# A change to a kernel

A Trainium2 kernel in raw Bass. Each change is traced through the code before it is run; then its result is given, and at the end why.

## The inputs

From the reference program:

~~~python
kernel_name = 'mk_decoder_postln_d1_seqx_r8_991e30'
~~~

The reference program's inputs, by name, type and shape:

~~~text
x: float32 [64, 128, 128]
ctx_768: float32 [64, 77, 96]
mask_BxS2_bf1: bool [64, 77]
L0_attn_W_qkv: float32 [128, 384]
L0_attn_b_qkv: float32 [384]
L0_attn_W_proj: float32 [128, 128]
L0_attn_b_proj: float32 [128]
L0_xattn_Wq: float32 [128, 128]
L0_xattn_Wk: float32 [96, 128]
L0_xattn_Wv: float32 [96, 128]
L0_xattn_Wo: float32 [128, 128]
L0_ffn_phi_w: float32 [2048, 128]
L0_ffn_phi_b: float32 [2048]
L0_ffn_expert_w: float32 [64, 128, 128]
L0_ffn_expert_b: float32 [64, 128]
~~~

## The kernel

This version passes the check below. Parts that the changes do not touch are left out, as marked.

~~~python
from contextlib import ExitStack
import numpy as np
import concourse.bass as bass
from concourse import mybir
ALU = mybir.AluOpType
ACT = mybir.ActivationFunctionType
X = mybir.AxisListType.X
F32 = mybir.dt.float32
F32R = mybir.dt.float32r
F16 = mybir.dt.float16
BF16 = mybir.dt.bfloat16
U8 = mybir.dt.uint8
B, S, D = 64, 128, 128
# ... lines 14 to 17 left out
EXPERTS, SLOTS = 64, 32
# ... lines 19 to 32 left out
def reach(eng, sem, value):
    if not isinstance(value, int) or value > 0:
        eng.wait_ge(sem, value)
class Store:
    def __init__(self, nc, ctx, stage):
        self.nc, self.ctx, self.stage = nc, ctx, stage
    def sb(self, name, shape, dt=F32):
        return self.ctx.enter_context(self.nc.sbuf_tensor(f"{self.stage}_{name}", shape, dt))
    def ps(self, name, shape, dt=F32):
        return self.ctx.enter_context(self.nc.psum_tensor(f"{self.stage}_{name}", shape, dt))
    def sem(self, name):
        return self.ctx.enter_context(self.nc.semaphore(f"{self.stage}_{name}"))
def setup(nc, io, w):
    with ExitStack() as ctx:
        st = Store(nc, ctx, "setup")
# ... lines 48 to 56 left out
        loaded, cross_loaded, rep, folded, evac = (
            st.sem(n) for n in ("loaded", "cross_loaded", "rep", "folded", "evac"))
        block = ctx.enter_context(nc.Block())
# ... lines 60 to 62 left out
        @block.sync
        def _(sync):
            for dst, src in loads:
                sync.dma_start(dst[:], src).then_inc(loaded, 16)
            sync.dma_start(w.mask[:], io["mask"]).then_inc(w.mask_loaded, 16)
        @block.scalar
        def _(act):
            for dst, src in cross_loads:
                act.dma_start(dst[:], src).then_inc(cross_loaded, 16)
            act.wait_ge(rep, 1)
            act.activation(warm[:], ones[:, 0:1], ACT.Exp)
        @block.vector
        def _(dve):
            dve.memset(ones[:], 1.0).then_inc(rep, 1)
            dve.memset(w.neg_half[:], -0.5)
            dve.memset(w.eps[:], EPS)
            dve.wait_ge(loaded, 16 * len(loads))
            dve.wait_ge(rep, 1)
            for n, c in enumerate((0, 2)):
                dve.tensor_scalar(brep[:, n, :], ones[:], bqkv[:, c:c + 1], None, ALU.mult).then_inc(rep, 1)
            dve.tensor_copy(w.ident16[:], w.ident)
            dve.tensor_scalar(w.neg_ident[:], w.ident, -1.0, None, ALU.mult)
            dve.wait_ge(cross_loaded, 16 * len(cross_loads))
            dve.tensor_scalar(w.xqs[:], w.xq[:], SCALE, None, ALU.mult)
            dve.wait_ge(folded, 1)
            dve.tensor_copy(w.m[:], pa[:, 0:128])
            dve.tensor_copy(w.w2a[:, 0:128], pa[:, 128:256])
            dve.tensor_copy(w.cvec[:], pb[:, 0:1])
# ... lines 91 to 96 stand in the diff
            pe.wait_ge(rep, 3)
            pe.matmul(pa[:, 0:128], wT[:, 0, :], wT[:, 1, :], start=True, stop=True)
            pe.matmul(pa[:, 128:256], wT[:, 2, :], wproj[:], start=True, stop=True)
            pe.matmul(pb[:, 0:1], wT[:, 1, :], bqkv[:, 0:1], start=True, stop=True)
            pe.matmul(pb[:, 1:2], wT[:, 0, :], bqkv[:, 1:2], start=True, stop=True)
            pe.matmul(pb[:, 2:3], brep[:, 0, :], bqkv[:, 1:2], start=True, stop=True)
            pe.matmul(pb[:, 128:256], brep[:, 1, :], wproj[:], start=True, stop=False)
            pe.matmul(pb[:, 128:256], ones[0:1, :], bproj[:], start=False, stop=True).then_inc(folded, 1)
def attention(nc, io, w):
    GB = 4
    GROUPS = B // GB
    x_in = io["x"].rearrange("(q b s) d -> q s b d", q=4, s=S)
    with ExitStack() as ctx:
        st = Store(nc, ctx, "attn")
# ... lines 111 to 117 left out
        mx = st.sb("mx", [128, GB])
# ... lines 119 to 125 left out
        mv = [st.sb(f"mv{i}", [128, GB, 2]) for i in range(2)]
        veps = st.sb("veps", [128, GB])
        rstd = [st.sb(f"rstd{i}", [128, GB]) for i in range(2)]
# ... lines 129 to 133 left out
        xT_loaded = [st.sem("xT_loaded0"), st.sem("xT_loaded1")]
        x_loaded = [st.sem(f"x_loaded{q}") for q in range(4)]
        (u_made, v_made, s_made, uT_ready, v_ready, rb_ready, a_ready, f_ready, p_ready, pT_made, pT_ready,
         o_made, mv_ready, rstd_ready, shift_ready, x1_ready, x1T_made, x1T_kept, low_ready, band_done, f2_done,
         mx_done, y_chain, pool_chain) = (
            st.sem(n) for n in ("u_made", "v_made", "s_made", "uT_ready", "v_ready", "rb_ready", "a_ready",
# ... lines 140 to 146 stand in the diff
        def groups(k, lag):
            return [k - lag] if 0 <= k - lag < GROUPS else []
        STEPS = range(GROUPS + 5)
        @block.gpsimd
        def _(pool):
# ... lines 152 to 157 stand in the diff
                    pool.tensor_tensor(band[4][:], band[1][:], band[2][:], ALU.add).then_inc(low_ready, 1)
                for g in groups(k, 3):
                    pool.wait_ge(mv_ready, g + 1)
                    pool.tensor_tensor(veps[:], mv[g % 2][:, :, 1], w.eps[:, 0:GB], ALU.add).then_inc(pool_chain, 1)
                    pool.wait_ge(pool_chain, g + 1)
                    reach(pool, x1_ready, g - 1)
                    pool.tensor_tensor(rstd[g % 2][:], veps[:], w.neg_half[:, 0:GB], ALU.pow).then_inc(rstd_ready, 1)
        @block.sync
        def _(sync):
            for g in range(GROUPS):
                reach(sync, s_made, g - 1)
                sync.dma_start(xTg[g % 2][:], io["xT"][:, residual(g)]).then_inc(xT_loaded[g % 2], 16)
                if g == 1:
                    sync.wait_ge(fill_made, 1)
                    sync.dma_start(w.fill_by_batch, w.fills[:]).then_inc(w.fill_stored, 16)
            for r in range(3):
                sync.dma_start(w.cg[r][:], io["ctxT"][:, r * 2 * JP:(r + 1) * 2 * JP]).then_inc(w.c_loaded[r], 16)
        @block.tensor
        def _(pe):
# ... lines 177 to 217 left out
        def _(act):
            for k in STEPS:
# ... lines 220 to 229 left out
                for g in groups(k, 2):
                    act.wait_ge(pT_made, g + 1)
                    reach(act, o_made, g - 1)
                    act.copy(pT[g % 2][:], psT[:]).then_inc(pT_ready, 1)
                for g in groups(k, 5):
                    act.wait_ge(x1T_made, g + 1)
                    act.copy(w.x1T[:, residual(g)], psX[:]).then_inc(x1T_kept, 1)
# ... lines 237 to 254 left out
        def _(dve):
            dve.wait_ge(w.mask_loaded, 16)
            dve.memset(w.fills[:, J:JP], -FILL)
            dve.tensor_scalar(w.fills[:, 0:J], w.mask[:], 1.0, FILL, ALU.subtract, ALU.mult).then_inc(fill_made, 1)
            for k in STEPS:
                for g in groups(k, 1):
# ... lines 261 to 265 left out
                    dve.tensor_scalar(band[2][:], av, T_01, -0.4, ALU.is_lt, ALU.mult).then_inc(band_done, 1)
                for g in groups(k, 0):
                    dve.wait_ge(v_made, g + 1)
                    reach(dve, a_ready, g)
                    dve.tensor_scalar(rb[:].rearrange("p (i b) -> p i b", i=2), V[:, :, :, 128], w.beta[:], SCALE,
                                      ALU.add, ALU.mult).then_inc(rb_ready, 1)
# ... lines 272 to 275 left out
                for g in groups(k, 3):
# ... lines 277 to 298 left out
                    ins.then_inc(mv_ready, 1)
                for g in groups(k, 1):
# ... lines 301 to 308 left out
                    dve.tensor_tensor(f2[g % 2][:], band[5][:], av, ALU.mult).then_inc(f2_done, 1)
# ... lines 310 to 312 left out
                for g in groups(k, 3):
                    dve.wait_ge(rstd_ready, g + 1)
                    reach(dve, x1_ready, g - 1)
                    dve.scalar_tensor_tensor(out=shift[g % 2][:], in0=mv[g % 2][:, :, 0], scalar=-1.0,
                                             in1=rstd[g % 2][:], op0=ALU.mult, op1=ALU.mult).then_inc(shift_ready, 1)
                for g in groups(k, 1):
                    dve.wait_ge(mx_done, g + 1)
                    dve.tensor_scalar(nb[g % 2][:], mx[:], -0.5, None, ALU.mult).then_inc(f_ready, 1)
def attend_context(nc, io, w):
# ... lines 322 to 324 left out
    with ExitStack() as ctx:
        st = Store(nc, ctx, "cross")
# ... lines 327 to 332 left out
        mx = [st.sb(f"mx{i}", [128, 128], F32R) for i in range(2)]
# ... lines 334 to 336 left out
        rs = st.sb("rs", [128, 128])
        oT = [st.sb(f"oT{i}", [128, 128]) for i in range(2)]
        y = [st.sb(f"y{i}", [128, 128]) for i in range(2)]
        stats = st.sb("stats", [128, 6])
# ... lines 341 to 347 stand in the diff
        psP = banks[0:J]
        psW = banks[:].rearrange("d i q t -> d (i q t)")
        psO = st.ps("O", [128, 2, 128])
        psM = st.ps("M", [128, 512])
        QUERY, KEY = slice(0, 256), slice(256, WIDE)
        stored = st.sem("stored")
        packed = [st.sem("packed0"), st.sem("packed1")]
        qk_made, high_ready, low_ready, kd_ready, v_made, vd_ready = (
            st.sem(n) for n in ("qk_made", "high_ready", "low_ready", "kd_ready", "v_made", "vd_ready"))
# ... lines 357 to 364 stand in the diff
        block = ctx.enter_context(nc.Block())
        PACKS = 6 * 16
        STEPS = range(-4, B + 4)
        def is_batch(n):
            return 0 <= n < B
# ... lines 370 to 375 left out
        def tokens(n):
            return slice(n * 128, n * 128 + 128)
        @block.sync
        def _(sync):
            def load_context(r):
                sync.wait_ge(v_made, r - 2)
                sync.dma_start(cg[r % 3][:], io["ctxT"][:, r * 2 * JP:(r + 1) * 2 * JP]).then_inc(c_loaded[r % 3], 16)
            sync.wait_ge(pack_set, 2)
            sync.wait_ge(w.fill_stored, 16)
            for r in range(PAIRS):
                if 3 <= r + 1 < PAIRS:
                    load_context(r + 1)
                if r == 4:
                    sync.dma_start(w.phi[:], io["phi"].rearrange("(c r) d -> r c d", r=128)).then_inc(w.phi_loaded, 16)
                    sync.dma_start(w.bias[:], io["phi_b"]).then_inc(w.phi_loaded, 16)
                sync.wait_ge(low_ready, r + 1)
                sync.dma_start(halves[r % 2].rearrange("h p c -> p h c"), qk[:].bitcast(F32))\
                    .then_inc(stored, 16)
                sync.wait_ge(stored, 16 * (r + 1))
                reach(sync, t_made, 2 * r - 2)
                own = pack[r % 2][:].bitcast(F32)
                fill = w.fill[r:r + 1].unsqueeze(1).to_broadcast([4, 4, 2 * JP])
                sync.dma_start(own[3:128:32, :, KEY], fill).then_inc(packed[r % 2], 16)
                high, low = (halves[r % 2, i].rearrange("(e q) c -> e q c", q=4) for i in range(2))
                for j, cols, src in ((0, slice(0, WIDE), high), (1, QUERY, low), (1, KEY, high), (2, QUERY, high),
                                     (2, KEY, low)):
                    sync.dma_start(own[j:128:4, :, cols], src[:, :, cols]).then_inc(packed[r % 2], 16)
        @block.tensor
        def _(pe):
            held = []
            def take_bank(reader, count):
                for sem, value in held:
                    pe.wait_ge(sem, value)
                held[:] = [(reader, count)]
            def queries_keys(r):
                take_bank(low_ready, r + 1)
                pe.wait_ge(c_loaded[r % 3], 16 * (r // 3 + 1))
                pe.matmul(psM[:, QUERY], w.xqs[:], w.x1T[:, r * 256:(r + 1) * 256], start=True, stop=True)
                pe.matmul(psM[:, KEY], w.xk[:], cg[r % 3][:], start=True, stop=True).then_inc(qk_made, 1)
            def own_values(r):
                take_bank(vd_ready, r + 1)
                for b in range(2):
                    ins = pe.matmul(psM[0:J, b * 128:(b + 1) * 128], cg[r % 3][:, b * JP:b * JP + J], w.xv[:],
                                    start=True, stop=True)
                ins.then_inc(v_made, 1)
            def turn_max(n):
                pe.wait_ge(mx_ready, 2 * n + 2)
                take_bank(mT_ready, n + 1)
                pe.matmul(psM[:, 0:128], mx[n % 2][:], w.neg_ident[:], start=True, stop=True).then_inc(m_made, 1)
            def project(n):
                pe.wait_ge(oT_ready, n + 1)
# ... lines 427 to 435 stand in the diff
                    pe.wait_ge(packed[r % 2], PACKS * (r // 2 + 1))
                pe.wait_ge(kd_ready, 2 * n + half + 1)
                reach(pe, mx_ready, 2 * n + half)
                for i in range(2):
# ... lines 440 to 443 left out
            def turned_scores(n):
                r, b = n // 2, n % 2
                reach(pe, e_ready, n)
                for q in range(4):
                    for i in range(4):
                        row = pack[r % 2][32 * i:32 * i + 32, q, :]
                        pe.matmul(psP[:, i, q, :], row[:, 256 + b * JP:256 + b * JP + J], row[:, b * 128:b * 128 + 128],
                                  start=(q == 0), stop=False, skip_group_check=True)
            def shift(n):
                pe.wait_ge(mT_ready, n + 1)
                for q in range(4):
                    for i in range(4):
                        gr = slice(32 * i, 32 * i + 32)
                        ins = pe.matmul(psP[:, i, q, :], pick[gr, q, 0:J], mT[gr, :], start=False, stop=True,
                                        skip_group_check=True)
                ins.then_inc(t_made, 1)
            def values(n, part):
                if part == 0:
                    pe.wait_ge(vd_ready, n // 2 + 1)
                    pe.wait_ge(e_ready, n + 1)
# ... lines 464 to 468 left out
            def sums(n, part):
                for i in range(2 * part, 2 * part + 2):
                    for q in range(4):
                        ins = pe.matmul(psO[32 * q:32 * q + 32, 1, :], od[:, 32 * i:32 * i + 32], pT[n % 2][:, i, q, :],
                                        start=(i == 0), stop=(i == 3), skip_group_check=True)
                if part == 1:
                    ins.then_inc(av_made, 1)
            def turn_weights(c):
                pe.wait_ge(diff_done, c + 1)
                pe.wait_ge(e_ready, B)
                for p in range(4 * c, 4 * c + 4):
                    ins = pe.transpose(psW[:, p * 128:(p + 1) * 128], w.diff[:, p, :], w.ident)
                ins.then_inc(w_made, 1)
            for n in STEPS:
# ... lines 483 to 486 left out
                if is_batch(n):
# ... lines 488 to 492 left out
                if is_batch(n - 2):
                    values(n - 2, 0)
                if is_batch(n):
                    scores(n, 1)
                if is_batch(n - 2):
                    values(n - 2, 1)
                if is_batch(n - 3):
# ... lines 500 to 510 stand in the diff
                    shift(n)
                if n == B:
                    turn_weights(0)
# ... lines 514 to 517 left out
        @block.scalar
        def _(act):
            def exponentials(n, half):
# ... lines 521 to 525 left out
                if half == 1:
                    ins.then_inc(e_ready, 1)
            def weights_high(c):
                b = slice(c * 512, (c + 1) * 512)
                act.wait_ge(w_made, c + 1)
                act.copy(w.w1h[:, b], psW[:, b]).then_inc(wh_done, 1)
            for n in STEPS:
# ... lines 533 to 540 left out
                if is_batch(n - 1):
                    exponentials(n - 1, 0)
                for r in projected(n):
                    act.wait_ge(qk_made, r + 1)
                    reach(act, stored, 16 * r)
                    act.copy(qk[:, 0, :], psM[:, 0:WIDE]).then_inc(high_ready, 1)
                for r in valued(n):
                    act.wait_ge(v_made, r + 1)
                    act.wait_ge(vd_clear, 1)
                    reach(act, av_made, 2 * r - 4)
                    act.copy(blocks(vd[r % 3][0:J]), psM[0:J, 0:256].rearrange("j (c h e) -> j c h e", c=8, h=4))\
# ... lines 552 to 571 stand in the diff
                for i in range(3):
                    ins = dve.memset(vd[i][:], 0.0)
                ins.then_inc(vd_clear, 1)
            def split_low(r):
                dve.wait_ge(high_ready, r + 1)
                dve.tensor_tensor(qk[:, 1, :], psM[:, 0:WIDE], qk[:, 0, :], ALU.subtract)\
                    .then_inc(low_ready, 1)
            def peak(n, half):
# ... lines 580 to 582 left out
                dve.tensor_reduce(mx[n % 2][:].rearrange("t (i q) -> t q i", i=4)[:, 2 * half:2 * half + 2, :],
                                  psS[:, :, 0:HW].rearrange("p q (i t) -> p q i t", i=4), X, ALU.max)\
                    .then_inc(mx_ready, 1)
            def add_residual(n):
                dve.wait_ge(pj_made, n + 1)
                reach(dve, x2_kept, n - 1)
                dve.tensor_tensor(y[n % 2][:], psM[:, 0:128], w.xres[:, tokens(n)], ALU.add).then_inc(y_done, 1)
                dve.wait_ge(y_done, n + 1)
                dve.bn_stats(stats[:], y[n % 2][:]).then_inc(st_done, 1)
            def aggregate(n):
# ... lines 593 to 610 stand in the diff
                reach(dve, pj_made, n - 1)
                dve.tensor_tensor(oT[n % 2][:], psO[:, 0, :], rs[:], ALU.mult).then_inc(oT_ready, 1)
            def differences(chunks):
                for c in chunks:
                    p = slice(4 * c, 4 * c + 4)
                    dve.tensor_tensor(w.diff[:, p, 0:127], w.phi[:, p, 0:127],
                                      w.phi[:, p, 127:128].to_broadcast([128, 4, 127]), ALU.subtract)\
                       .then_inc(diff_done, 1)
            def weights_low(c):
                b = slice(c * 512, (c + 1) * 512)
                dve.wait_ge(wh_done, c + 1)
                dve.tensor_tensor(w.w1l[:, b], psW[:, b], w.w1h[:, b], ALU.subtract)
            for n in STEPS:
# ... lines 624 to 627 left out
                if is_batch(n):
# ... lines 629 to 631 left out
                if is_batch(n):
                    peak(n, 1)
                if is_batch(n - 3):
                    add_residual(n - 3)
                    aggregate(n - 3)
                if is_batch(n - 4):
# ... lines 638 to 645 stand in the diff
                if n == B - 1:
                    dve.wait_ge(qk_made, PAIRS)
                    dve.wait_ge(w.phi_loaded, 32)
                    dve.tensor_copy(w.diff[:, :, 127], w.bias[:])
# ... lines 650 to 656 left out
        @block.gpsimd
        def _(pool):
            pool.memset(od[:], 0.0).then_inc(od_set, 1)
            pool.wait_ge(od_set, 1)
            pool.memset(blocks(od[0:J].unsqueeze(1)), 1.0).then_inc(od_set, 1)
            for i in range(2):
                pool.wait_ge(od_set, i + 2)
                pool.memset(pT[i][64:128], 0.0).then_inc(od_set, 1)
            pool.wait_ge(od_set, 4)
            def own_keys(n):
                r, b = n // 2, n % 2
                pool.wait_ge(packed[r % 2], PACKS * (r // 2 + 1))
                reach(pool, s_made, 2 * n - 2)
                keys = pack[r % 2][:, :, 256 + b * JP:256 + (b + 1) * JP].unsqueeze(2)
                for q in (slice(0, 2), slice(2, 4)):
                    pool.tensor_tensor(kd[n % 2][:, q], keys[:, q].to_broadcast([128, 2, 4, JP]),
                                       w.own.unsqueeze(1).unsqueeze(3).to_broadcast([128, 2, 4, JP]), ALU.mult)\
                        .then_inc(kd_ready, 1)
            def normalise(n):
                pool.wait_ge(mv_ready, n + 1)
                pool.tensor_tensor(veps[:], mv[n % 2][:, 1:2], w.eps[:, 0:1], ALU.add).then_inc(ve_done, 1)
                pool.wait_ge(ve_done, n + 1)
                reach(pool, x2_kept, n - 1)
                pool.tensor_tensor(rstd[n % 2][:], veps[:], w.neg_half[:, 0:1], ALU.pow).then_inc(rstd_ready, 1)
                pool.wait_ge(rstd_ready, n + 1)
                pool.tensor_scalar(w.xres[:, tokens(n)], y[n % 2][:], mv[n % 2][:, 0:1], rstd[n % 2][:],
                                   ALU.subtract, ALU.mult).then_inc(x2_kept, 1)
            for n in STEPS:
                if is_batch(n + 1):
                    own_keys(n + 1)
                if is_batch(n - 3):
                    normalise(n - 3)
def gather_slots(nc, io, w, psX):
# ... lines 690 to 692 left out
    with ExitStack() as ctx:
        st = Store(nc, ctx, "gather")
        mx = [st.sb(f"mx{i}", [128, 2, 16], F32R) for i in range(2)]
# ... lines 696 to 704 left out
        psL = [st.ps(f"L{i}", [128, 2, 512]) for i in range(2)]
        x2h_ready, x2l_ready = st.sem("x2h_ready"), st.sem("x2l_ready")
        (l_made, low_max, mx_ready, kept, shifted, e_ready, sum_done, rinv_ready, d_ready, d_read, dh_ready, dl_ready,
         x_made) = (
            st.sem(n) for n in ("l_made", "low_max", "mx_ready", "kept", "shifted", "e_ready", "sum_done", "rinv_ready",
                                "d_ready", "d_read", "dh_ready", "dl_ready", "x_made"))
        stored = [st.sem(f"stored{i}") for i in range(KEEPS)]
        block = ctx.enter_context(nc.Block())
# ... lines 713 to 718 left out
        def _(sync):
            sync.dma_start(w.we[:], io["expert_w"].rearrange("n d h -> d n h")).then_inc(w.we_loaded, 16)
            sync.dma_start(w.beT[:], io["expert_bT"]).then_inc(w.be_loaded, 16)
            for u in range(UNITS):
                sync.wait_ge(kept, 2 * u + 2)
                sync.dma_start(w.kept[rows(u), u % 2], keep[u % KEEPS][:]).then_inc(stored[u % KEEPS], 16)
            for i in range(KEEPS):
                sync.wait_ge(stored[i], 16 * len(range(i, UNITS, KEEPS)))
        @block.tensor
        def _(pe):
            for k in ORDER:
                for u in units(k, 0):
# ... lines 731 to 736 left out
                    ins.then_inc(l_made, 1)
                for u in units(k, 1):
                    pe.wait_ge(mx_ready, u + 1)
# ... lines 740 to 744 left out
                    ins.then_inc(shifted, 1)
# ... lines 746 to 757 left out
        def _(act):
            def keep_bank(u, i):
                act.copy(keep[u % KEEPS][:, :, 16 * i:16 * i + 16],
                         psL[u % 2][:, i, :].rearrange("t (n p) -> t p n", n=16)[:, MADE:SLOTS, :]).then_inc(kept, 1)
            for k in ORDER:
                for u in units(k, 0):
                    act.wait_ge(l_made, u + 1)
                    reach(act, stored[u % KEEPS], 16 * (u // KEEPS))
                    keep_bank(u, 1)
                for u in units(k, 1):
                    act.wait_ge(shifted, u + 1)
                    reach(act, d_ready, u - 1)
                    act.activation(e[u % 2][:], psL[u % 2][:].rearrange("p i (n s) -> p i n s", n=16), ACT.Exp)\
                        .then_inc(e_ready, 1)
# ... lines 772 to 774 left out
                for u in units(k, 2):
                    t, j = u // 2, u % 2
                    if j == 0:
                        reach(act, x_made, u - 2)
                        act.copy(x2h[t % 2][:], w.xres[:, rows(u)]).then_inc(x2h_ready, 1)
                    act.wait_ge(d_ready, u + 1)
                    reach(act, x_made, u - 1)
                    act.copy(dh[j][:], dd[u % 4][:, 0, :]).then_inc(dh_ready, 1)
        @block.vector
        def _(dve):
            for k in ORDER:
                for u in units(k, 0):
                    by_expert = psL[u % 2][:].rearrange("p i (n s) -> p i n s", n=16)
                    dve.wait_ge(l_made, u + 1)
                    reach(dve, shifted, u - 1)
                    dve.tensor_reduce(mx[u % 2][:, 0, :], by_expert[:, 0], X, ALU.max).then_inc(low_max, 1)
                    dve.wait_ge(kept, 2 * u + 1)
                    dve.tensor_reduce(mx[u % 2][:, 1, :], by_expert[:, 1], X, ALU.max).then_inc(mx_ready, 1)
                for u in units(k, 1):
                    dve.wait_ge(e_ready, u + 1)
                    reach(dve, rinv_ready, u - 1)
                    dve.tensor_reduce(rsum[u % 2][:].rearrange("p (i n) -> p i n", i=2), e[u % 2][:], X, ALU.add)\
                        .then_inc(sum_done, 1)
                    dve.wait_ge(sum_done, u + 1)
                    reach(dve, d_ready, u - 1)
                    dve.reciprocal(rinv[u % 2][:], rsum[u % 2][:]).then_inc(rinv_ready, 1)
# ... lines 801 to 808 left out
        def _(pool):
            for k in ORDER:
                for u in units(k, 3):
                    pool.wait_ge(dh_ready, u + 1)
                    reach(pool, x_made, u - 1)
                    pool.tensor_tensor(dl[u % 2][:], dd[u % 4][:, 0, :], dh[u % 2][:], ALU.subtract).then_inc(dl_ready, 1)
                for u in units(k, 1):
                    pool.wait_ge(rinv_ready, u + 1)
                    reach(pool, d_read, u - 3)
                    reach(pool, dl_ready, u - 3)
                    pool.tensor_tensor(
                        dd[u % 4][:].rearrange("p i (n s) -> p i n s", n=16), e[u % 2][:],
                        rinv[u % 2][:].rearrange("p (i n) -> p i n", i=2).unsqueeze(3).to_broadcast([128, 2, 16, 32]),
                        ALU.mult).then_inc(d_ready, 1)
def run_experts(nc, w, psX):
    with ExitStack() as ctx:
        st = Store(nc, ctx, "expert")
        xt = st.sb("xt", [128, 4, 512])
        stats = st.sb("stats", [128, 16, 6])
        mv = st.sb("mv", [128, 16, 2])
        veps = st.sb("veps", [128, 16])
        rstd = st.sb("rstd", [128, 16])
# ... lines 831 to 837 left out
        (xt_ready, t_made, st_done, mv_ready, ve_done, rstd_ready, n_ready, z_ready, zT_made, zT_ready, y_made,
         y_ready, yT_made, yT_ready, yk_made) = (
            st.sem(n) for n in ("xt_ready", "t_made", "st_done", "mv_ready", "ve_done", "rstd_ready", "n_ready",
                                "z_ready", "zT_made", "zT_ready", "y_made", "y_ready", "yT_made", "yT_ready", "yk_made"))
        block = ctx.enter_context(nc.Block())
        PARTS = [range(4 * c, 4 * c + 4) for c in range(4)]
        @block.vector
        def _(dve):
            for c in range(4):
                dve.tensor_scalar(xt[:, c, :], psX[:, c, :], 65000.0, -33000.0, ALU.min, ALU.max).then_inc(xt_ready, 1)
            def statistics(c):
# ... lines 849 to 851 left out
                ins.then_inc(st_done, 1)
                dve.wait_ge(st_done, c + 1)
# ... lines 854 to 856 left out
                ins.then_inc(mv_ready, 1)
            def normalise(c):
                dve.wait_ge(rstd_ready, c + 1)
                for k in PARTS[c]:
                    ins = dve.tensor_scalar(n[:, k, :], psT[:, k, :], mv[:, k, 0:1], rstd[:, k:k + 1],
                                            ALU.subtract, ALU.mult)
                ins.then_inc(n_ready, 1)
# ... lines 864 to 876 left out
        def _(pool):
            for low, high in ((w.w1h, w.w2h), (w.w1l, w.w2l)):
                pool.tensor_copy(high[:].rearrange("d (p n) -> d n p", n=EXPERTS),
                                 low[:].rearrange("d (n p) -> d n p", n=EXPERTS)[:, :, 0:MADE])
            for c in range(4):
                p = slice(4 * c, 4 * c + 4)
                pool.wait_ge(mv_ready, c + 1)
                pool.tensor_tensor(veps[:, p], mv[:, p, 1], w.eps[:, p], ALU.add).then_inc(ve_done, 1)
                pool.wait_ge(ve_done, c + 1)
                pool.tensor_tensor(rstd[:, p], veps[:, p], w.neg_half[:, p], ALU.pow).then_inc(rstd_ready, 1)
        @block.tensor
        def _(pe):
# ... lines 889 to 925 left out
        def _(act):
            def keep_products(c):
                act.wait_ge(y_made, c + 1)
                act.copy(y[:, 4 * c:4 * c + 4, :], psY[:, c, :].rearrange("s (k h) -> s k h", k=4)).then_inc(y_ready, 1)
            for c in range(4):
                p = slice(4 * c, 4 * c + 4)
                act.wait_ge(n_ready, c + 1)
                act.activation(z[:, p, :], n[:, p, :], ACT.Tanh).then_inc(z_ready, 1)
                act.wait_ge(zT_made, c + 1)
                act.copy(zT[:, c, :], psT[:, p, :].rearrange("d k s -> d (k s)")).then_inc(zT_ready, 1)
                if c > 1:
                    keep_products(c - 2)
            keep_products(2)
            keep_products(3)
            for c in range(4):
                act.wait_ge(yk_made, c + 1)
                act.copy(w.yk[:, 4 * c:4 * c + 4, :], psT[:, 4 * c:4 * c + 4, :])
def mix_slots(nc, w, out):
# ... lines 944 to 946 left out
    with ExitStack() as ctx:
        st = Store(nc, ctx, "mix")
# ... lines 949 to 951 left out
        mx = [st.sb(f"mx{i}", [128, 16], F32R) for i in range(2)]
        e = [st.sb(f"e{i}", [128, 16, EXPERTS]) for i in range(2)]
        sums = [st.sb(f"sums{i}", [128, 16]) for i in range(2)]
        rinv = [st.sb(f"rinv{i}", [128, 16]) for i in range(2)]
        cc = [st.sb(f"c{i}", [128, 16, EXPERTS]) for i in range(2)]
# ... lines 957 to 959 left out
        mv = [st.sb(f"mv{i}", [128, 2]) for i in range(2)]
        veps = st.sb("veps", [128, 1])
        rstd = [st.sb(f"rstd{i}", [128, 1]) for i in range(2)]
        shift = [st.sb(f"shift{i}", [128, 1]) for i in range(2)]
        res = [st.sb(f"res{i}", [128, 2, 128]) for i in range(2)]
# ... lines 965 to 973 stand in the diff
        loaded = [st.sem(f"loaded{i}") for i in range(READS)]
        stored = [st.sem("stored0"), st.sem("stored1")]
        block = ctx.enter_context(nc.Block())
        def units(k, lag):
# ... lines 978 to 981 left out
        @block.sync
        def _(sync):
            def load(t):
                reach(sync, less_ready, t - READS + 1)
                sync.dma_start(read[t % READS][:], w.kept[t * 128:(t + 1) * 128]).then_inc(loaded[t % READS], 16)
            for t in range(READS - 1):
                load(t)
            for t in range(TILES + 4):
                if t + READS - 1 < TILES:
                    load(t + READS - 1)
                if t >= 4 and t % 2 == 0:
                    p = (t - 4) // 2
                    sync.wait_ge(res_ready, 2 * p + 2)
                    sync.dma_start(out[p * 256:(p + 1) * 256, :].rearrange("(b s) d -> s b d", b=2), res[p % 2][:])\
                        .then_inc(stored[p % 2], 16)
            for i in range(2):
                sync.wait_ge(stored[i], 16 * (TILES // 4))
        @block.tensor
        def _(pe):
            for k in ORDER:
                for t in tiles(k, 0):
                    at = slice(t * 128, t * 128 + 128)
                    reach(pe, e_ready, 2 * t - 3)
                    for n, (xs, ws) in enumerate(((w.xh, w.w2h), (w.xl, w.w2h), (w.xh, w.w2l))):
                        for i in range(2):
                            ins = pe.matmul(psL[t % 2][:, i, :], xs[:, at], ws[:, 512 * i:512 * i + 512],
                                            start=n == 0, stop=n == 2)
# ... lines 1009 to 1019 stand in the diff
                    if u % 2 == 0:
                        reach(pe, y_done, t - 1)
                    for c in range(8):
                        ins = pe.matmul(psY[t % 2][:, 0:128], cT[u % 2][:, c, :], w.yk[:, 8 * (u % 2) + c, :],
                                        start=(u % 2 == 0 and c == 0), stop=(u % 2 == 1 and c == 7))
                    ins.then_inc(cT_read, 1)
                for u in units(k, 2):
                    pe.wait_ge(c_ready, u + 1)
                    reach(pe, cT_ready, u)
                    for c in range(8):
                        ins = pe.transpose(psT[:, c, :], cc[u % 2][:, 2 * c:2 * c + 2, :], w.ident)
                    ins.then_inc(cT_made, 1)
        @block.scalar
        def _(act):
            for k in ORDER:
                for u in units(k, 3):
                    act.wait_ge(cT_made, u + 1)
                    reach(act, cT_read, u - 1)
                    act.copy(cT[u % 2][:], psT[:]).then_inc(cT_ready, 1)
# ... lines 1039 to 1044 stand in the diff
                    act.wait_ge(less_ready, t + 1)
                    act.activation(e[1][:].rearrange("t p (i n) -> t i p n", i=2), less[t % 2][:], ACT.Exp)\
                        .then_inc(e_ready, 1)
                for t in tiles(k, 8):
                    act.wait_ge(shift_ready, t + 1)
                    if t >= 4:
                        act.wait_ge(stored[t // 2 % 2], 16 * (t // 4))
                    act.activation(res[t // 2 % 2][:, t % 2, :], y[t % 2][:], ACT.Identity, bias=shift[t % 2][:],
                                   scale=rstd[t % 2][:]).then_inc(res_ready, 1)
        @block.vector
        def _(dve):
            def invert_sums(u):
                dve.wait_ge(e_ready, u + 1)
                dve.tensor_reduce(sums[u % 2][:], e[u % 2][:], X, ALU.add).then_inc(sum_done, 1)
                dve.wait_ge(sum_done, u + 1)
                reach(dve, c_ready, u - 1)
                dve.reciprocal(rinv[u % 2][:], sums[u % 2][:]).then_inc(rinv_ready, 1)
            for k in ORDER:
                for t in tiles(k, 2):
                    invert_sums(2 * t + 1)
# ... lines 1065 to 1070 stand in the diff
                    dve.wait_ge(loaded[t % READS], 16 * (t // READS + 1))
# ... lines 1072 to 1077 stand in the diff
                    dve.tensor_tensor(y[t % 2][:], psY[t % 2][:, 0:128], w.xres[:, t * 128:(t + 1) * 128], ALU.add)\
                        .then_inc(y_done, 1)
                    dve.wait_ge(y_done, t + 1)
                    dve.bn_stats(stats[:], y[t % 2][:]).then_inc(st_done, 1)
                    dve.wait_ge(st_done, t + 1)
                    dve.memset(w.scratch[:], 0.0)
                    dve.bn_aggr(mv[t % 2][:], stats[:]).then_inc(mv_ready, 1)
                for t in tiles(k, 1):
                    invert_sums(2 * t)
        @block.gpsimd
        def _(pool):
            def divide(u):
                pool.wait_ge(rinv_ready, u + 1)
                reach(pool, cT_made, u - 1)
                pool.tensor_tensor(cc[u % 2][:], e[u % 2][:],
                                   rinv[u % 2][:].unsqueeze(2).to_broadcast([128, 16, EXPERTS]), ALU.mult)\
                    .then_inc(c_ready, 1)
            for k in ORDER:
# ... lines 1096 to 1098 left out
                for t in tiles(k, 1):
                    pool.wait_ge(high_ready, t + 1)
                    reach(pool, e_ready, 2 * t - 2)
                    pool.tensor_tensor(less[t % 2][:], read[t % READS][:],
                                       high[t % 2][:].unsqueeze(1).unsqueeze(3).to_broadcast([128, 2, 16, 32]),
                                       ALU.subtract).then_inc(less_ready, 1)
                for t in tiles(k, 7):
                    pool.wait_ge(mv_ready, t + 1)
                    pool.tensor_tensor(veps[:], mv[t % 2][:, 1:2], w.eps[:, 0:1], ALU.add).then_inc(ve_done, 1)
                    pool.wait_ge(ve_done, t + 1)
                    reach(pool, res_ready, t - 1)
                    pool.tensor_tensor(rstd[t % 2][:], veps[:], w.neg_half[:, 0:1], ALU.pow).then_inc(rstd_ready, 1)
                    pool.wait_ge(rstd_ready, t + 1)
# ... lines 1112 to 1115 left out
def decoder_block(nc, io, out):
    with ExitStack() as ctx:
        st = Store(nc, ctx, "kept")
        w = Weights()
        x1T_space = ExitStack()
        w.xres = st.sb("xres", [128, TOKENS])
        w.xh = st.sb("xh", [128, TOKENS], F32R)
        w.xl = st.sb("xl", [128, TOKENS], F32R)
        w.consts = st.sb("consts", [128, C_END])
        w.ident = w.consts[:, C_IDENT:C_ROW]
# ... lines 1126 to 1129 left out
        w.neg_ident = st.sb("neg_ident", [128, 128], F32R)
# ... lines 1131 to 1133 left out
        w.c_loaded = [st.sem(f"c_loaded{i}") for i in range(3)]
        w.mask_loaded, w.fill_stored = st.sem("mask_loaded"), st.sem("fill_stored")
        w.phi_loaded, w.we_loaded, w.be_loaded = (st.sem(n) for n in ("phi_loaded", "we_loaded", "be_loaded"))
# ... lines 1137 to 1194 left out
~~~

## The check

Each version is built for the chip and then run in the instruction-level simulator with its race detector on. The run must end, and the outputs must be finite and agree with the reference within bounds. A version can fail by a data race, a semaphore race, a deadlock, NaN or inf, wrong values, a read of memory that it has not written, or a refusal by the build. The simulator fills memory that was never written with NaN and refuses most reads of bytes that still belong to an earlier tile.

## Change 1, to the kernel above

~~~diff
--- before.py
+++ after.py
@@ -91,6 +91,9 @@
             dve.tensor_copy(w.w2a[:, 128:129], pb[:, 1:2])
             dve.tensor_copy(w.beta[:], pb[:, 2:3])
             dve.tensor_copy(w.b2[:], pb[:, 128:256]).then_inc(evac, 1)
+        @block.gpsimd
+        def _(pool):
+            pool.memset(w.xh[96:128].bitcast(F32), 1.0)
         @block.tensor
         def _(pe):
             pe.wait_ge(loaded, 16 * len(loads))
@@ -140,7 +143,7 @@
                                 "f_ready", "p_ready", "pT_made", "pT_ready", "o_made", "mv_ready",
                                 "rstd_ready", "shift_ready", "x1_ready", "x1T_made", "x1T_kept", "low_ready",
                                 "band_done", "f2_done", "mx_done", "y_chain", "pool_chain"))
-        fill_made = st.sem("fill_made")
+        fill_made, row_set = st.sem("fill_made"), st.sem("row_set")
         block = ctx.enter_context(nc.Block())
         def residual(g):
             return slice(g * 512, (g + 1) * 512)
@@ -152,6 +155,8 @@
             for q in range(4):
                 pool.dma_start(w.xres[:, q * 2048:(q + 1) * 2048].rearrange("s (b d) -> s b d", d=D), x_in[q])\
                     .then_inc(x_loaded[q], 16)
+            pool.memset(w.xl[96:128].bitcast(F32), 0.0).then_inc(row_set, 1)
+            pool.wait_ge(row_set, 1)
             for k in STEPS:
                 for g in groups(k, 1):
                     pool.wait_ge(band_done, 3 * g + 1)
@@ -341,7 +346,6 @@
         mv = [st.sb(f"mv{i}", [128, 2]) for i in range(2)]
         veps = st.sb("veps", [128, 1])
         rstd = [st.sb(f"rstd{i}", [128, 1]) for i in range(2)]
-        xp = [st.sb(f"xp{i}", [128, 128]) for i in range(2)]
         halves = nc.dram_tensor("cross_halves", (2, 2, 128, WIDE), F32, kind="Internal").ap()
         psS = st.ps("S", [128, 2, 512])
         banks = st.ps("P", [128, 4, 4, 128])
@@ -357,8 +361,8 @@
         s_made, mx_ready, m_made, mT_ready, t_made, e_ready, av_made, rs_ready, oT_ready = (
             st.sem(n) for n in ("s_made", "mx_ready", "m_made", "mT_ready", "t_made", "e_ready", "av_made", "rs_ready",
                                 "oT_ready"))
-        pj_made, y_done, st_done, mv_ready, ve_done, rstd_ready, x2_ready, x2_kept, xT_made, xh_ready, xl_ready = (
-            st.sem(n) for n in ("pj_made", "y_done", "st_done", "mv_ready", "ve_done", "rstd_ready", "x2_ready",
+        pj_made, y_done, st_done, mv_ready, ve_done, rstd_ready, x2_kept, xT_made, xh_ready, xl_ready = (
+            st.sem(n) for n in ("pj_made", "y_done", "st_done", "mv_ready", "ve_done", "rstd_ready",
                                 "x2_kept", "xT_made", "xh_ready", "xl_ready"))
         diff_done, w_made, wh_done = (st.sem(n) for n in ("diff_done", "w_made", "wh_done"))
         pack_set, consts_set, vd_clear, od_set = (st.sem(n) for n in ("pack_set", "consts_set", "vd_clear", "od_set"))
@@ -427,9 +431,9 @@
                 take_bank(y_done, n + 1)
                 pe.matmul(psM[:, 0:128], oT[n % 2][:], w.xo[:], start=True, stop=True).then_inc(pj_made, 1)
             def turn_x2(n):
-                pe.wait_ge(x2_ready, n + 1)
+                pe.wait_ge(x2_kept, n + 1)
                 take_bank(xl_ready, n + 1)
-                pe.transpose(psM[:, 0:128], xp[n % 2][:], w.ident).then_inc(xT_made, 1)
+                pe.transpose(psM[:, 0:128], w.xres[:, tokens(n)], w.ident).then_inc(xT_made, 1)
             def scores(n, half):
                 r, b = n // 2, n % 2
                 if half == 0:
@@ -500,11 +504,11 @@
                     project(n - 3)
                 if is_batch(n - 2):
                     sums(n - 2, 0)
+                if is_batch(n):
+                    turn_max(n)
+                    turned_scores(n)
                 if is_batch(n - 4):
                     turn_x2(n - 4)
-                if is_batch(n):
-                    turned_scores(n)
-                    turn_max(n)
                 if is_batch(n - 2):
                     sums(n - 2, 1)
                 if is_batch(n):
@@ -552,20 +556,19 @@
                         .then_inc(vd_ready, 1)
                 if is_batch(n - 1):
                     exponentials(n - 1, 1)
-                if is_batch(n - 4):
-                    act.wait_ge(xT_made, n - 3)
-                    act.copy(w.xh[:, tokens(n - 4)], psM[:, 0:128]).then_inc(xh_ready, 1)
                 if is_batch(n):
                     act.wait_ge(m_made, n + 1)
                     reach(act, t_made, n)
                     act.copy(mT[:], psM[:, 0:128]).then_inc(mT_ready, 1)
+                if is_batch(n - 4):
+                    act.wait_ge(xT_made, n - 3)
+                    act.copy(w.xh[0:127, tokens(n - 4)], psM[0:127, 0:128]).then_inc(xh_ready, 1)
         @block.vector
         def _(dve):
             for i in range(2):
                 dve.tensor_copy(pack[i][:, :, QUERY], w.fill_row.unsqueeze(2).to_broadcast([128, 4, 256]))
                 dve.memset(pack[i][:, :, KEY].bitcast(F32), 0.0).then_inc(pack_set, 1)
             for i in range(2):
-                dve.memset(xp[i][:, 127:128], 1.0)
                 dve.memset(mx[i][:].bitcast(F32), 0.0)
             dve.tensor_copy(pick[:], w.sel.unsqueeze(2).to_broadcast([128, 4, JP])).then_inc(consts_set, 1)
             def clear_values():
@@ -593,18 +596,13 @@
                 dve.wait_ge(st_done, n + 1)
                 dve.memset(w.scratch[:], 0.0)
                 dve.bn_aggr(mv[n % 2][:], stats[:]).then_inc(mv_ready, 1)
-            def normalise(n):
-                dve.wait_ge(rstd_ready, n + 1)
-                reach(dve, xT_made, n - 1)
-                dve.tensor_scalar(xp[n % 2][:, 0:127], y[n % 2][:, 0:127], mv[n % 2][:, 0:1], rstd[n % 2][:],
-                                  ALU.subtract, ALU.mult).then_inc(x2_ready, 1)
             def invert_sums(n):
                 dve.wait_ge(av_made, n + 1)
                 reach(dve, oT_ready, n)
                 dve.reciprocal(rs[:], psO[:, 1, :]).then_inc(rs_ready, 1)
             def low_part(n):
                 dve.wait_ge(xh_ready, n + 1)
-                dve.tensor_tensor(w.xl[:, tokens(n)], psM[:, 0:128], w.xh[:, tokens(n)], ALU.subtract)\
+                dve.tensor_tensor(w.xl[0:127, tokens(n)], psM[0:127, 0:128], w.xh[0:127, tokens(n)], ALU.subtract)\
                     .then_inc(xl_ready, 1)
             def divide(n):
                 dve.wait_ge(rs_ready, n + 1)
@@ -638,8 +636,6 @@
                     low_part(n - 4)
                 if n == B + 2:
                     weights_low(1)
-                if is_batch(n - 3):
-                    normalise(n - 3)
                 if is_batch(n - 2):
                     invert_sums(n - 2)
                     divide(n - 2)
@@ -965,9 +961,9 @@
         psL = [st.ps(f"L{i}", [128, 2, 512]) for i in range(2)]
         psT = st.ps("T", [128, 8, 128])
         psY = [st.ps(f"Y{i}", [128, 512]) for i in range(2)]
-        (l_made, mx_ready, shifted, high_ready, less_ready, e_ready, sum_done, rinv_ready, c_ready, cT_made, cT_ready,
+        (l_made, mx_ready, shifted, lowered, high_ready, less_ready, e_ready, sum_done, rinv_ready, c_ready, cT_made, cT_ready,
          cT_read) = (
-            st.sem(n) for n in ("l_made", "mx_ready", "shifted", "high_ready", "less_ready", "e_ready", "sum_done",
+            st.sem(n) for n in ("l_made", "mx_ready", "shifted", "lowered", "high_ready", "less_ready", "e_ready", "sum_done",
                                 "rinv_ready", "c_ready", "cT_made", "cT_ready", "cT_read"))
         y_done, st_done, mv_ready, ve_done, rstd_ready, shift_ready, res_ready = (
             st.sem(n) for n in ("y_done", "st_done", "mv_ready", "ve_done", "rstd_ready", "shift_ready", "res_ready"))
@@ -1009,11 +1005,9 @@
                     ins.then_inc(l_made, 1)
                 for t in tiles(k, 1):
                     pe.wait_ge(mx_ready, t + 1)
-                    for i in range(2):
-                        ins = pe.matmul(psL[t % 2][:, i, :], w.neg_ident[:],
-                                        mx[t % 2][:, 8 * i:8 * i + 8].unsqueeze(2).to_broadcast([128, 8, EXPERTS]),
-                                        start=False, stop=True, skip_group_check=True)
-                    ins.then_inc(shifted, 1)
+                    pe.matmul(psL[t % 2][:, 0, :], w.neg_ident[:],
+                              mx[t % 2][:, 0:8].unsqueeze(2).to_broadcast([128, 8, EXPERTS]),
+                              start=False, stop=True, skip_group_check=True).then_inc(shifted, 1)
                 for u in units(k, 4):
                     t = u // 2
                     pe.wait_ge(cT_ready, u + 1)
@@ -1039,6 +1033,7 @@
                 for t in tiles(k, 1):
                     reach(act, c_ready, 2 * t - 1)
                     act.wait_ge(shifted, t + 1)
+                    act.wait_ge(lowered, t + 1)
                     act.activation(e[0][:].rearrange("t p n -> t (p n)"),
                                    psL[t % 2][:].rearrange("t i x -> t (i x)"), ACT.Exp).then_inc(e_ready, 1)
                     reach(act, c_ready, 2 * t)
@@ -1065,6 +1060,7 @@
                 for t in tiles(k, 0):
                     dve.wait_ge(l_made, t + 1)
                     reach(dve, shifted, t - 1)
+                    reach(dve, lowered, t - 1)
                     dve.tensor_reduce(mx[t % 2][:].rearrange("t (i p) -> t i p", i=2),
                                       psL[t % 2][:].rearrange("t i (p n) -> t i p n", p=8), X, ALU.max)\
                         .then_inc(mx_ready, 1)
@@ -1072,6 +1068,11 @@
                     reach(dve, less_ready, t - 1)
                     dve.tensor_reduce(high[t % 2][:], read[t % READS][:].rearrange("t i p n -> t p i n"),
                                       mybir.AxisListType.XY, ALU.max).then_inc(high_ready, 1)
+                    dve.wait_ge(mx_ready, t + 1)
+                    second = psL[t % 2][:, 1, :].rearrange("t (p n) -> t p n", p=8)
+                    dve.tensor_tensor(second, second,
+                                      mx[t % 2][:, 8:16].bitcast(F32).unsqueeze(2).to_broadcast([128, 8, EXPERTS]),
+                                      ALU.subtract).then_inc(lowered, 1)
                 for t in tiles(k, 7):
                     dve.wait_ge(cT_read, 2 * t + 2)
                     reach(dve, res_ready, t - 1)
~~~

### Trace

1. The hunks, in order.
- a. `setup`: Pool memset of `w.xh[96:128].bitcast(F32)` to 1.0, no semaphore.
- b. `attention`: new semaphore `row_set`.
- c. `attention`, Pool: memset of `w.xl[96:128].bitcast(F32)` to 0.0, increments `row_set`, waits for 1.
- d. `xp` removed.
- e. `x2_ready` removed.
- f. `turn_x2` waits on `x2_kept` and transposes `w.xres[:, tokens(n)]`.
- g. PE order becomes `turn_max(n)`, `turned_scores(n)`, `turn_x2(n - 4)`; all but the middle one use `psM`.
- h. ACT order becomes the `mT` copy, then the `xh` copy, cut to partitions 0:127.
- i. The `xp` memset is removed.
- j. DVE `normalise` is removed; `low_part` is cut to partitions 0:127.
- k. The call of `normalise` is removed.
- l. `mix_slots`: new semaphore `lowered`.
- m. The PE shift covers bank 0 of `psL[t % 2]` only.
- n. ACT also waits on `lowered`.
- o. DVE waits `lowered >= t - 1` before the max.
- p. DVE subtracts `mx[:, 8:16]` in place from bank 1 of `psL[t % 2]`.

2. Values of row 127 (a, c, f, h, j). Before, column 127 of `xp` held 1.0, so row 127 of the transpose gave `xh` = 1.0 and `xl` = 1.0 − 1.0 = 0. The memsets give these constants directly. Rows 0..126 come from `xres`, which Pool writes as `(y - mv) * rstd`, the formula of the removed DVE op. The arithmetic is unchanged.

3. Order of the memsets. Does anything order the unsignalled `xh` memset before the ACT write to rows 96..126 two blocks later? The passing kernel already hands data across blocks this way: `dve.memset(w.neg_half[:], -0.5)` has no increment and Pool reads it in `attention`. The block boundary likely carries such data, though the boundary's code is not printed; this pair alone does not show it, since Pool's read also stands behind `mv_ready`. Whether `w.xh` or `w.xl` serve as scratch in `attention` lies in left-out lines. The `xl` memset is followed by `pool.wait_ge(row_set, 1)`, met by its own single increment.

4. Legality of the new writers (a, c). `w.xh` and `w.xl` are `F32R` and are read by `pe.matmul(psL..., xs[:, at], ...)`. Row 127 is now written only through an F32 view. The passing kernel has `dve.memset(mx[i][:].bitcast(F32), 0.0)` on an `F32R` tile that a matmul reads, so this form builds on DVE. For a Pool memset and for 1.0 the Trainium skill does not say; 1.0 is exact in any rounding. Partition 96 starts a quadrant and 0:127 starts at 0. Pool touches SBUF only. This stays an open build risk, not a shown fault.

5. The `xres` read (f). Pool's `normalise(n)` increments `x2_kept` once per batch in order, so `x2_kept >= n + 1` means tile n is written: n = 0 needs 1, n = 63 needs 64, the final count. DVE's earlier read of that tile in `add_residual(n)` precedes Pool's write through `y_done`, `st_done`, `mv_ready`. No printed line rewrites the tile in this block.

6. Waits removed with DVE `normalise` (j). It held `rstd_ready >= n + 1` and `xT_made >= n - 1`. The second guarded `xp` only. The first also told DVE that Pool had read `mv[n % 2]`. Reuse of `y[n % 2]` and `mv[n % 2]` is covered by `reach(dve, x2_kept, n - 1)` in `add_residual(n)`: for n = 2 it needs 1, Pool's last read of slot 0, and it precedes `aggregate(2)`.

7. The `psM` chain (g, h). At step 10 PE takes the bank for `project(7)` (held: `y_done` 8), then `turn_max(10)` waits `y_done >= 8` and holds `mT_ready` 11, then `turn_x2(6)` waits `mT_ready >= 11` and holds `xl_ready` 7. The next taker waits `xl_ready >= 7`. Each writer still waits for the last reader, and ACT copies `mT` then `xh` in the same order as PE produces them.

8. Cycle test at step 10. DVE runs `peak(10, 1)` (`mx_ready` 22), `add_residual(7)` (needs `pj_made` 8, issued before `turn_max`; `x2_kept` 6), `low_part(6)` (needs `xh_ready` 7), `invert_sums(8)` (needs `av_made` 9). `xh_ready` 7 needs `xT_made` 7, which needs `mT_ready` 11, `m_made` 11, `mx_ready` 22 and `y_done` 8, all earlier on DVE. `x2_kept` 7 is Pool's `normalise(6)` in step 9, after `own_keys(10)`, which `scores(10)` needs anyway. The `mT` copy needs `t_made >= 10`, from `shift(9)`. `av_made` 9 follows `turn_x2(6)` on PE and is awaited after `low_part(6)`. At steps 64..67 only `project` and `turn_x2` alternate; `turn_x2(63)` waits `xl_ready` 63 or `y_done` 64, both reachable. Parts of the step bodies are left out; no cycle shows in print.

9. PSUM banks in `mix_slots` (m, p). `psL[i]` is 2 × 512 fp32, two banks of 2 KiB. After `mx_ready`, PE accumulates into bank 0 while DVE reads and writes bank 1. The Trainium skill, PSUM — Partial Sum Buffer, states that different banks run clean and that a VectorE instruction takes at most one PSUM tensor input. Here `second` is the output and one input, the other input is SBUF, and the write is fp32. DVE's max over both banks completes before either, by `pe.wait_ge(mx_ready, t + 1)` and `dve.wait_ge(mx_ready, t + 1)`. The bank-1 group closes with `stop=n == 2`, and the next use opens with `start=True`, so DVE's write meets no accumulation.

10. ACT reads both banks after `shifted >= t + 1` and `lowered >= t + 1`; for t = 0 both 1, one increment per tile. PE's rewrite for tile t waits `e_ready >= 2t - 3`: for t = 2 that is 1, the `e[0]` exponential of tile 0, which itself waited on `lowered` 1. The guard covers DVE's write too.

11. `mx[t % 2]` reuse (o). For t = 2, `shifted >= 1` and `lowered >= 1` cover PE's and DVE's reads of slot 0 by tile 0. Columns 8:16 are written by the reduce under the same name. Shapes: `[128, 8, 64]` on all three operands, 8 × 64 = 512.

12. DVE now stalls on `loaded` and `less_ready >= t - 1` before `lowered`. `less_ready` t − 1 is tile t − 2, needing `high_ready` t − 1 and `e_ready >= 2t - 6`, exponentials of tile t − 3 or earlier, whose `lowered` came earlier on DVE. `load(t)` needs `less_ready` of tile t − READS. The first store waits `res_ready` 2 after loads up to `READS + 3`, in unchanged order; tile 1 finishes at lag 8 as before, and DVE already stalled on `loaded` at this place.

13. Weighing. No printed line gives a race, cycle or wrong value. The residual risks are a build refusal for the Pool memsets on `F32R` tiles and an unseen use of `xh` or `xl`. The riskiest new access is DVE's in-place write to bank 1, closed by `dve.wait_ge(mx_ready, t + 1)` before it and `act.wait_ge(lowered, t + 1)` after it. The forecast is a pass.

Verdict before the run: it passes the check (chance of passing: 66 in 100).

### Result

The version passed the check. It also gave the right result on a Trainium2 chip.

## Why change 1 passed

A near version failed with a data race:

~~~text
RaceCondition: Serialization hazard (Pool instruction with Q7 core 0 writing SBUF partitions 96-111 then Pool instruction with Q7 core 6 writing SBUF partitions 96-111): the earlier instruction is Pool instruction #10 and engine Pool is only synchronized with Pool instructions through #5 when the current instruction issues; two Q7 cores both reading, or both writing, the same 16 SBUF partitions at the same time can corrupt data and hang the Pool engine (seen on trn2 hardware). Make the Pool engine wait for the earlier instruction's completion before it issues the current one.
Earlier instruction:
[cut]
~~~

From that version to this one:

~~~diff
--- before.py
+++ after.py
@@ -144,5 +144,5 @@
                                 "rstd_ready", "shift_ready", "x1_ready", "x1T_made", "x1T_kept", "low_ready",
                                 "band_done", "f2_done", "mx_done", "y_chain", "pool_chain"))
-        fill_made = st.sem("fill_made")
+        fill_made, row_set = st.sem("fill_made"), st.sem("row_set")
         block = ctx.enter_context(nc.Block())
         def residual(g):
@@ -156,5 +156,6 @@
                 pool.dma_start(w.xres[:, q * 2048:(q + 1) * 2048].rearrange("s (b d) -> s b d", d=D), x_in[q])\
                     .then_inc(x_loaded[q], 16)
-            pool.memset(w.xl[96:128].bitcast(F32), 0.0)
+            pool.memset(w.xl[96:128].bitcast(F32), 0.0).then_inc(row_set, 1)
+            pool.wait_ge(row_set, 1)
             for k in STEPS:
                 for g in groups(k, 1):
~~~

The weak place was `pool.memset(w.xl[96:128].bitcast(F32), 0.0)` in `attention`. The next Pool compute instruction is `pool.tensor_tensor(band[4][:], band[1][:], band[2][:], ALU.add)`, behind `band_done`, which DVE increments and which says nothing about the memset.

The near version lacked `.then_inc(row_set, 1)` and `pool.wait_ge(row_set, 1)` and failed. The earlier instruction is cut from the message, but the repair adds a wait on the memset alone, so it is the memset (core 0 on partitions 96-111); the later one is likely the `band[4]` write (core 6).

The deciding rule comes from the message: two Q7 cores must not both write, or both read, the same 16 partitions at once, so Pool must wait for the earlier completion. It speaks of partitions, and this pair writes different tensors. The Trainium skill, GPSIMD Engine Reference, says that consecutive Pool instructions are no barrier between cores. On trn2 this hazard has been seen to corrupt data and hang the engine, as the message says.

The old code keeps the same guard: `pool.wait_ge(od_set, 4)` follows the `pT[i][64:128]` memsets. The passing version was right on a chip; no chip run of the near version is shown.

The trace in hindsight. The forecast missed the line that mattered: step 3 saw `pool.wait_ge(row_set, 1)` but never asked what it orders, and step 13 ranked the bank-1 write riskiest. Steps 5 to 7 and 9 to 11 closed, from the printed lines, the risks that they name.

Step 8, "`xl_ready` 63 or `y_done` 64": `turn_x2(63)` waits `xl_ready` 63; `y_done` 64 is awaited by `turn_x2(62)`. Step 12, "tile t − 3 or earlier": `e_ready` 2t − 6 is the second exponential of tile t − 4. Step 6, "told DVE that Pool had read `mv[n % 2]`": `rstd_ready` covers only the `veps` read; Pool's `tensor_scalar` reads `mv[n % 2]` after it, and `x2_kept` covers that read.

Steps 3, 8 and 12 rested on left-out lines, step 4 on a DVE precedent. The result settles that the Pool memsets on `F32R` tiles build, and that the `xh` and `xl` constants survive to their readers.

To carry over. When a change adds a Pool instruction on a partition range that does not start at 0, look at the next Pool instruction that touches those partitions, in any tensor, and check that between them Pool waits for the first one's completion, or passes an explicit drain or, as the `xh` memset does here, the block boundary.
